# A change to a kernel

A Trainium2 kernel in Tile. Each change is traced through the code before it is run; then its result is given, and at the end why.

## The inputs

From the reference program:

~~~python
kernel_name = 'mk_recurrent_d2_jaxref_r8_923da4'
~~~

The reference program's inputs, by name, type and shape:

~~~text
L0_attn_x: float32 [16, 256, 128]
L0_attn_conv_w: float32 [128, 1, 4]
L0_attn_conv_b: float32 [128]
L0_attn_W_r: float32 [128, 128]
L0_attn_b_r: float32 [128]
L0_attn_W_i: float32 [128, 128]
L0_attn_b_i: float32 [128]
L0_attn_log_a: float32 [128]
L0_attn_W_out: float32 [128, 128]
L0_attn_gamma: float32 [128]
L0_ffn_ln1_g: float32 [128]
L0_ffn_ln1_b: float32 [128]
L0_ffn_w_qkv: float32 [128, 384]
L0_ffn_b_qkv: float32 [384]
L0_ffn_w_o: float32 [128, 128]
L0_ffn_b_o: float32 [128]
L0_ffn_ln2_g: float32 [128]
L0_ffn_ln2_b: float32 [128]
L0_ffn_gate_w: float32 [128, 8]
L0_ffn_gate_b: float32 [8]
L0_ffn_W1: float32 [8, 128, 512]
L0_ffn_b1: float32 [8, 512]
L0_ffn_W2: float32 [8, 512, 128]
L0_ffn_b2: float32 [8, 128]
L1_attn_qkv_w: float32 [384, 128]
L1_attn_q_norm_w: float32 [8]
L1_attn_q_norm_b: float32 [8]
L1_attn_k_norm_w: float32 [8]
L1_attn_k_norm_b: float32 [8]
L1_attn_proj_w: float32 [128, 128]
L1_attn_proj_b: float32 [128]
L1_ffn_w_gate: float32 [352, 128]
L1_ffn_w_up: float32 [352, 128]
L1_ffn_w_down: float32 [128, 352]
~~~

## The kernel

This version passes the check below.

~~~python
from contextlib import ExitStack
import numpy as np
import concourse.bass as bass
import concourse.tile as tile
from concourse import mybir
from concourse._compat import with_exitstack
from concourse.masks import make_identity
F32 = mybir.dt.float32
U32 = mybir.dt.uint32
AF = mybir.ActivationFunctionType
ALU = mybir.AluOpType
AX = mybir.AxisListType
P = 128
D = 128
B = 16
L = 256
NTOK = B * L
TB = 512
NBLK = NTOK // TB
NT = TB // P
NS = TB // L
H = 16
DK = D // H
E = 8
DFF = 512
NFC = DFF // P
I1 = 352
SCALE = DK ** (-0.5)
V_CONVW, V_CONVB, V_BR, V_BI, V_LOGA = 0, 4, 5, 6, 7
V_LN1G, V_LN1B, V_BQ, V_BK, V_LN2G, V_LN2B = 8, 9, 10, 11, 12, 13
V_QNW, V_QNB, V_KNW, V_KNB = 14, 15, 16, 17
V_B1 = 18
V_B2 = V_B1 + E * NFC
NV = V_B2 + E
R_GAMMA, R_BV, R_BO, R_PB, R_GB = 0, 128, 256, 384, 512
NR = 520
W_R, W_I, W_OUT, W_QKV, W_O, W_QKV1, W_P1, W_GATE = 0, 128, 256, 384, 768, 896, 1280, 1408
NW = 1416
C_MASK, C_OH, C_IOTA = 0, 4, 4 + 8 * P
NC = C_IOTA + 8
@with_exitstack
def recurrent_block_kernel(
    ctx: ExitStack,
    tc: tile.TileContext,
    x: bass.AP,
    vecs: bass.AP,
    rows: bass.AP,
    wmat: bass.AP,
    w1: bass.AP,
    w2: bass.AP,
    wgu: bass.AP,
    wdn: bass.AP,
    consts: bass.AP,
    out: bass.AP,
):
    nc = tc.nc
    cp = ctx.enter_context(tc.tile_pool(name="cp", bufs=1))
    p1 = ctx.enter_context(tc.tile_pool(name="p1", bufs=1))
    p2 = ctx.enter_context(tc.tile_pool(name="p2", bufs=2))
    sm = ctx.enter_context(tc.tile_pool(name="sm", bufs=3))
    p3 = ctx.enter_context(tc.tile_pool(name="p3", bufs=3))
    psum = ctx.enter_context(tc.tile_pool(name="psum", bufs=8, space=bass.MemoryType.PSUM))
    def bank(name):
        return psum.tile([P, TB], F32, tag="bank", name=name)
    xbs = {}
    def load_x(i):
        xbs[i] = p2.tile([P, NT, D], F32, tag="xb", name=f"xb{i}")
        nc.sync.dma_start(
            out=xbs[i], in_=x[i * TB : (i + 1) * TB, :].rearrange("(t p) d -> p t d", p=P)
        )
    load_x(0)
    vec = cp.tile([P, NV], F32, name="vec")
    nc.scalar.dma_start(out=vec, in_=vecs)
    wm = cp.tile([P, NW], F32, name="wm")
    nc.sync.dma_start(out=wm[:, :W_QKV], in_=wmat[:, :W_QKV])
    nc.sync.dma_start(out=wm[:, W_QKV:], in_=wmat[:, W_QKV:])
    cst = cp.tile([P, NC], F32, name="cst")
    nc.scalar.dma_start(out=cst, in_=consts)
    row = cp.tile([P, NR], F32, name="row")
    nc.scalar.dma_start(out=row, in_=rows.partition_broadcast(P))
    ident = cp.tile([P, P], F32, name="ident")
    make_identity(nc, ident)
    neghalf = cp.tile([P, 1], F32, name="neghalf")
    nc.gpsimd.memset(neghalf, -0.5)
    w1s = cp.tile([P, E, DFF], F32, name="w1s")
    w2s = cp.tile([P, E, NFC, D], F32, name="w2s")
    for e in range(0, E, 2):
        nc.gpsimd.dma_start(
            out=w1s[:, e : e + 2, :], in_=w1[e : e + 2].rearrange("e d f -> d e f")
        )
        nc.gpsimd.dma_start(
            out=w2s[:, e : e + 2], in_=w2[e : e + 2].rearrange("e (c p) d -> p e c d", p=P)
        )
    def v(c, n=1):
        return vec[:, c : c + n]
    def oh(j):
        return cst[:, C_OH + j * P : C_OH + (j + 1) * P]
    def bc(ap, k):
        return ap.unsqueeze(2).to_broadcast([ap.shape[0], ap.shape[1], k])
    def bt(ap, k):
        return ap.unsqueeze(1).to_broadcast([ap.shape[0], k, ap.shape[1]])
    def inv_sqrt(dst, src, mul, eps):
        nc.gpsimd.tensor_scalar(dst, src, mul, eps, ALU.mult, ALU.add)
        nc.gpsimd.tensor_tensor(dst, dst, neghalf.to_broadcast(list(dst.shape)), ALU.pow)
    def normalize(dst, src, eps, name):
        st = sm.tile([P, NT, 6], F32, tag="st", name=f"st_{name}")
        mv = sm.tile([P, NT, 2], F32, tag="mv", name=f"mv_{name}")
        rstd = sm.tile([P, NT], F32, tag="rstd", name=f"rstd_{name}")
        for t in range(NT):
            nc.vector.bn_stats(st[:, t, :], src[:, t, :])
        for t in range(NT):
            nc.vector.bn_aggr(mv[:, t, :], st[:, t, :])
        inv_sqrt(rstd, mv[:, :, 1], 1.0, eps)
        for t in range(NT):
            nc.vector.tensor_scalar(
                dst[:, t, :], src[:, t, :], mv[:, t, 0:1], rstd[:, t : t + 1], ALU.subtract, ALU.mult
            )
    def transposed(src, name):
        pt = bank(f"pt_{name}")
        for t in range(NT):
            nc.tensor.transpose(pt[:, t * P : (t + 1) * P], src[:, t, :], ident)
        return pt
    def fp4(src, n, name, parts=P):
        nb = n // 16
        am = sm.tile([P, nb], F32, tag=f"q_am{n}", name=f"am_{name}", bufs=1)[:parts]
        rs = sm.tile([P, nb], F32, tag=f"q_rs{n}", name=f"rs_{name}", bufs=1)[:parts]
        sg = p1.tile([P, n], F32, tag="q_sg", name=f"sg_{name}")[:parts]
        y = p1.tile([P, n], F32, tag="q_y", name=f"y_{name}")[:parts]
        t = p1.tile([P, n], F32, tag="q_t", name=f"t_{name}")[:parts]
        c = p1.tile([P, n], F32, tag="q_c", name=f"c_{name}")[:parts]
        def blocks(ap):
            return ap.rearrange("p (b k) -> p b k", k=16)
        nc.scalar.activation(y, src, AF.Abs)
        nc.scalar.activation(sg, src, AF.Sign)
        nc.vector.tensor_reduce(am, blocks(src), AX.X, ALU.max, apply_absolute_value=True)
        nc.vector.tensor_scalar(am, am, 1.0 / 6.0, 1e-12, ALU.mult, ALU.max)
        nc.vector.reciprocal(rs, am)
        nc.vector.tensor_scalar(am, am, 0.5, None, ALU.mult)
        nc.gpsimd.tensor_tensor(blocks(y), blocks(y), bc(rs, 16), ALU.mult)
        nc.vector.tensor_scalar(t, y, 5.0, 2.0, ALU.is_gt, ALU.mult)
        nc.vector.scalar_tensor_tensor(t, y, 3.5, t, ALU.is_gt, ALU.add)
        nc.vector.scalar_tensor_tensor(t, y, 2.5, t, ALU.is_gt, ALU.add)
        nc.vector.tensor_scalar(c, y, 1.75, None, ALU.is_gt)
        nc.vector.scalar_tensor_tensor(c, y, 1.25, c, ALU.is_gt, ALU.add)
        nc.vector.scalar_tensor_tensor(c, y, 0.75, c, ALU.is_gt, ALU.add)
        nc.vector.scalar_tensor_tensor(c, y, 0.25, c, ALU.is_gt, ALU.add)
        nc.vector.scalar_tensor_tensor(t, t, 2.0, c, ALU.mult, ALU.add)
        nc.gpsimd.tensor_tensor(t, t, sg, ALU.mult)
        nc.gpsimd.tensor_tensor(blocks(t), blocks(t), bc(am, 16), ALU.mult)
        return t
    def attention(qT, kTm, vx, name):
        on = p1.tile([P, NT, D], F32, tag="on", name=f"on_{name}")
        steps = [(b, jp, g, qc) for b in range(NS) for jp in range(2) for g in range(4) for qc in range(2)]
        pes, pTs, pos = {}, {}, {}
        def weights(n):
            b, jp, g, qc = steps[n]
            o, r = b * L, 32 * g
            ps = bank(f"ps_{name}{n}").rearrange("p (j k) -> p j k", j=2)
            nc.tensor.matmul(
                ps,
                qT[r : r + 32, o + qc * P : o + (qc + 1) * P],
                kTm[r : r + 32, 2 * jp : 2 * jp + 2, o : o + L],
                start=True,
                stop=True,
            )
            nmx = sm.tile([P, 2], F32, tag="nmx", name=f"nmx_{name}{n}", bufs=6)
            nc.vector.tensor_reduce(nmx, ps, AX.X, ALU.max, negate=True)
            pes[n] = p3.tile([P, 2, L], F32, tag="pe", name=f"pe_{name}{n}")
            for jj in range(2):
                nc.scalar.activation(pes[n][:, jj, :], ps[:, jj, :], AF.Exp, bias=nmx[:, jj : jj + 1])
        def turn(n):
            b, jp, g, qc = steps[n]
            if qc == 0:
                pTs[n // 2] = p2.tile([P, 2, 2, 2, P], F32, tag="pT", name=f"pT_{name}{n}")
            pT = pTs[n // 2]
            pe = pes.pop(n)
            pt = bank(f"pt_{name}{n}").rearrange("p (j c q) -> p j c q", j=2, c=2)
            for jj in range(2):
                for kc in range(2):
                    nc.tensor.transpose(pt[:, jj, kc, :], pe[:, jj, kc * P : (kc + 1) * P], ident)
            if n % 3 == 2:
                nc.scalar.copy(pT[:, :, :, qc, :], pt)
            else:
                nc.vector.tensor_copy(pT[:, :, :, qc, :], pt)
        def sums(m):
            b, jp, g, _ = steps[2 * m]
            if g == 0:
                pos[m // 4] = bank(f"po_{name}{m}").rearrange("p (j q) -> p j q", j=2)
            po = pos[m // 4]
            pT = pTs.pop(m)
            for jj in range(2):
                for kc in range(2):
                    nc.tensor.matmul(
                        po[32 * g : 32 * g + 32, jj, :],
                        vx[:, 2 * b + kc, 4 * g + 2 * jp + jj, :],
                        pT[:, jj, kc].rearrange("p c q -> p (c q)"),
                        start=(kc == 0),
                        stop=(kc == 1),
                    )
        def divide(k):
            b, jp = divmod(k, 2)
            oTs = p1.tile([P, 2, 2, P], F32, tag="oTs", name=f"oTs_{name}{k}")
            nc.vector.tensor_copy(oTs.rearrange("p j c q -> p j (c q)"), pos.pop(k))
            pq = bank(f"pq_{name}{k}").rearrange("p (j c m) -> p j c m", j=2, c=2)
            for jj in range(2):
                for qc in range(2):
                    nc.tensor.transpose(pq[:, jj, qc, :], oTs[:, jj, qc, :], ident)
            pqv = pq.rearrange("p j c (g m) -> p j (c g) m", m=32)
            rd = sm.tile([P, 2, 8], F32, tag="rd", name=f"rd_{name}{k}")
            nc.vector.reciprocal(rd, pqv[:, :, :, DK])
            onv = on[:, 2 * b : 2 * b + 2, :].rearrange("p c (g j d) -> p j c g d", g=4, j=4)
            for jj in range(2):
                nc.vector.tensor_tensor(
                    onv[:, 2 * jp + jj],
                    pqv[:, jj, :, :DK].rearrange("p (c g) d -> p c g d", c=2),
                    bc(rd[:, jj, :], DK).rearrange("p (c g) d -> p c g d", c=2),
                    ALU.mult,
                )
        for n in range(len(steps) + 6):
            if n < len(steps):
                weights(n)
            if 0 <= n - 2 < len(steps):
                turn(n - 2)
            if n >= 4 and n % 2 == 0 and (n - 4) // 2 < len(steps) // 2:
                sums((n - 4) // 2)
            if n >= 12 and (n - 12) % 8 == 0:
                divide((n - 12) // 8)
        return on
    def masked_keys(kb, add, name):
        kTm = p1.tile([P, 4, TB], F32, tag="kTm", name=f"kTm_{name}")
        for j in range(4):
            m = cst[:, C_MASK + j : C_MASK + j + 1]
            for s in range(NS):
                nc.gpsimd.tensor_scalar(
                    kTm[:, j, s * L : (s + 1) * L],
                    kb[:, s * L : (s + 1) * L],
                    add if add is None or isinstance(add, float) else add[:, s : s + 1],
                    m,
                    ALU.add,
                    ALU.mult,
                )
        return kTm
    la = cp.tile([P, 6], F32, name="la")
    z = v(V_LOGA)
    nc.scalar.activation(la[:, 0:1], z, AF.Abs)
    nc.scalar.activation(la[:, 0:1], la[:, 0:1], AF.Exp, scale=-1.0)
    nc.vector.tensor_scalar(la[:, 1:2], la[:, 0:1], 1.0, None, ALU.add)
    nc.vector.tensor_scalar(la[:, 2:3], la[:, 1:2], 1.0, None, ALU.subtract)
    nc.vector.tensor_sub(la[:, 2:3], la[:, 0:1], la[:, 2:3])
    nc.vector.reciprocal(la[:, 3:4], la[:, 1:2])
    nc.vector.tensor_mul(la[:, 2:3], la[:, 2:3], la[:, 3:4])
    nc.scalar.activation(la[:, 4:5], la[:, 1:2], AF.Ln)
    nc.vector.tensor_add(la[:, 4:5], la[:, 4:5], la[:, 2:3])
    nc.vector.scalar_tensor_tensor(la[:, 5:6], z, 0.0, la[:, 4:5], ALU.min, ALU.subtract)
    c8 = cp.tile([P, 1], F32, name="c8")
    nc.vector.tensor_scalar(c8, la[:, 5:6], 8.0, None, ALU.mult)
    sv = cp.tile([P, 3], F32, name="sv")
    for k, c in enumerate((V_BQ, V_QNW, V_QNB)):
        nc.vector.tensor_scalar(sv[:, k : k + 1], v(c), SCALE, None, ALU.mult)
    wguT = cp.tile([P, 2 * I1], F32, name="wguT")
    wdT = cp.tile([P, 3, D], F32, name="wdT")
    raw_gu = p1.tile([P, 2, 4, D], F32, tag="qk", name="raw_gu")[:88]
    nc.scalar.dma_start(out=raw_gu, in_=wgu.rearrange("(a n p) k -> p a n k", p=88, a=2))
    for a in range(2):
        wq = fp4(raw_gu[:, a].rearrange("p n k -> p (n k)"), 4 * D, f"wgu{a}", parts=88)
        pt = bank(f"ptw{a}")
        for n in range(4):
            nc.tensor.transpose(pt[:, n * 88 : (n + 1) * 88], wq[:, n * D : (n + 1) * D], ident[:88, :88])
        nc.scalar.copy(wguT[:, a * I1 : (a + 1) * I1], pt[:, :I1])
    raw_d = p1.tile([P, I1], F32, tag="qk", name="raw_d")
    nc.scalar.dma_start(out=raw_d, in_=wdn)
    wq = fp4(raw_d, I1, "wdn")
    pt = bank("ptwd")
    CH = [(0, P), (P, P), (2 * P, I1 - 2 * P)]
    for c, (k0, kn) in enumerate(CH):
        nc.tensor.transpose(pt[:kn, c * P : (c + 1) * P], wq[:, k0 : k0 + kn], ident)
        nc.scalar.copy(wdT[:kn, c, :], pt[:kn, c * P : (c + 1) * P])
    vxs = [cp.tile([P, NT, H, 32], F32, name=f"vx{k}") for k in range(2)]
    for vx in vxs:
        nc.gpsimd.memset(vx[:, :, :, DK : DK + 1], 1.0)
        nc.gpsimd.memset(vx[:, :, :, DK + 1 :], 0.0)
    xns, s0s, x2s, x1s, xn1s, s1s = {}, {}, {}, {}, {}, {}
    def recurrence(i):
        xb = xbs[i]
        xn = xns[i] = p2.tile([P, NT, D], F32, tag="xn", name=f"xn{i}")
        normalize(xn, xb, 1e-5, f"a{i}")
        pt = transposed(xn, f"x{i}")
        ptv = pt.rearrange("p (s l) -> p s l", s=NS)
        xpad = p1.tile([P, NS, L + 3], F32, tag="xpad", name=f"xpad{i}")
        nc.gpsimd.memset(xpad[:, :, 0:3], 0.0)
        nc.scalar.copy(xpad[:, :, 3:], ptv)
        xc = p1.tile([P, TB], F32, tag="xc", name=f"xc{i}")
        xcv = xc.rearrange("p (s l) -> p s l", s=NS)
        nc.scalar.activation(xcv, ptv, AF.Identity, bias=v(V_CONVB), scale=v(V_CONVW + 3))
        for j in range(2, -1, -1):
            nc.vector.scalar_tensor_tensor(
                xcv, xpad[:, :, j : j + L], v(V_CONVW + j), xcv, ALU.mult, ALU.add
            )
        gates = []
        for w0, vb, nm in ((W_R, V_BR, "r"), (W_I, V_BI, "i")):
            pg = bank(f"pg{nm}{i}")
            nc.tensor.matmul(pg, wm[:, w0 : w0 + P], xc, start=True, stop=True)
            gt = p1.tile([P, TB], F32, tag=f"gate_{nm}", name=f"gate_{nm}{i}")
            nc.scalar.activation(gt, pg, AF.Sigmoid, bias=v(vb))
            gates.append(gt)
        a, inp = gates
        nc.gpsimd.tensor_tensor(inp, inp, xc, ALU.mult)
        nc.scalar.activation(a, a, AF.Exp, scale=c8)
        bs = p1.tile([P, TB], F32, tag="bs", name=f"bs{i}")
        nc.vector.scalar_tensor_tensor(bs, a, -1.0, a, ALU.mult, ALU.mult)
        nc.vector.tensor_scalar(bs, bs, 1.0, 0.0, ALU.add, ALU.max)
        nc.scalar.activation(bs, bs, AF.Sqrt)
        nc.gpsimd.tensor_tensor(bs, bs, inp, ALU.mult)
        hs = p1.tile([P, TB], F32, tag="hs", name=f"hs{i}")
        for s in range(NS):
            sl = slice(s * L, (s + 1) * L)
            nc.vector.tensor_tensor_scan(hs[:, sl], a[:, sl], bs[:, sl], 0.0, ALU.mult, ALU.add)
        po = bank(f"pout{i}").rearrange("p (t d) -> p t d", t=NT)
        for t in range(NT):
            nc.tensor.matmul(
                po[:, t, :], hs[:, t * P : (t + 1) * P], wm[:, W_OUT : W_OUT + P], start=True, stop=True
            )
        sq = p1.tile([P, NT, D], F32, tag="xc", name=f"sq{i}")
        nc.scalar.activation(sq, po, AF.Square)
        ms = sm.tile([P, NT], F32, tag="ms", name=f"ms{i}")
        nc.vector.tensor_reduce(ms, sq, AX.X, ALU.add)
        inv_sqrt(ms, ms, 1.0 / D, 1e-6)
        s0 = s0s[i] = p2.tile([P, NT, D], F32, tag="s0", name=f"s0{i}")
        for t in range(NT):
            nc.vector.scalar_tensor_tensor(
                s0[:, t, :],
                po[:, t, :],
                ms[:, t : t + 1],
                row[:, R_GAMMA : R_GAMMA + D],
                ALU.mult,
                ALU.mult,
            )
    def gate_attention(i):
        xn = xns.pop(i)
        hp = p1.tile([P, NT, D], F32, tag="hp", name=f"hp{i}")
        normalize(hp, xn, 1e-5, f"b{i}")
        pt = transposed(hp, f"h{i}")
        hT = p1.tile([P, TB], F32, tag="hT", name=f"hT{i}")
        nc.scalar.activation(hT, pt, AF.Identity, bias=v(V_LN1B), scale=v(V_LN1G))
        pq = bank(f"pq{i}")
        nc.tensor.matmul(pq, wm[:, W_QKV : W_QKV + P], hT, start=True, stop=True)
        qT = p1.tile([P, TB], F32, tag="qT", name=f"qT{i}")
        nc.scalar.activation(qT, pq, AF.Identity, bias=sv[:, 0:1], scale=SCALE)
        pk = bank(f"pk{i}")
        nc.tensor.matmul(pk, wm[:, W_QKV + P : W_QKV + 2 * P], hT, start=True, stop=True)
        kb = p1.tile([P, TB], F32, tag="kb", name=f"kb{i}")
        nc.scalar.activation(kb, pk, AF.Identity, bias=v(V_BK))
        kTm = masked_keys(kb, 0.0, f"a{i}")
        pv = bank(f"pv{i}").rearrange("p (t d) -> p t d", t=NT)
        for t in range(NT):
            nc.tensor.matmul(
                pv[:, t, :],
                hT[:, t * P : (t + 1) * P],
                wm[:, W_QKV + 2 * P : W_QKV + 3 * P],
                start=True,
                stop=True,
            )
        vx = vxs[0]
        for t in range(NT):
            nc.vector.tensor_tensor(
                vx[:, t, :, :DK],
                pv[:, t, :].rearrange("p (h d) -> p h d", d=DK),
                row[:, R_BV : R_BV + D].rearrange("p (h d) -> p h d", d=DK),
                ALU.add,
            )
        on = attention(qT, kTm, vx, f"a{i}")
        pt = transposed(on, f"o{i}")
        oT = p1.tile([P, TB], F32, tag="oT", name=f"oT{i}")
        nc.scalar.copy(oT, pt)
        po = bank(f"pwo{i}").rearrange("p (t d) -> p t d", t=NT)
        for t in range(NT):
            nc.tensor.matmul(
                po[:, t, :], oT[:, t * P : (t + 1) * P], wm[:, W_O : W_O + P], start=True, stop=True
            )
        x2 = x2s[i] = p2.tile([P, NT, D], F32, tag="x2", name=f"x2{i}")
        nc.gpsimd.tensor_tensor(x2, xn, bt(row[:, R_BO : R_BO + D], NT), ALU.add)
        nc.vector.tensor_tensor(x2, po, x2, ALU.add)
    def gate_experts(i):
        x2 = x2s.pop(i)
        hp = p1.tile([P, NT, D], F32, tag="hp", name=f"h2p{i}")
        normalize(hp, x2, 1e-5, f"c{i}")
        pt = transposed(hp, f"h2{i}")
        h2T = p2.tile([P, TB], F32, tag="h2T", name=f"h2T{i}")
        nc.scalar.activation(h2T, pt, AF.Identity, bias=v(V_LN2B), scale=v(V_LN2G))
        pl = bank(f"pl{i}")[:, : NT * E].rearrange("p (t e) -> p t e", t=NT)
        for t in range(NT):
            nc.tensor.matmul(
                pl[:, t, :], h2T[:, t * P : (t + 1) * P], wm[:, W_GATE : W_GATE + E], start=True, stop=True
            )
        lg = sm.tile([P, NT, E], F32, tag="lg", name=f"lg{i}")
        nc.vector.tensor_tensor(lg, pl, bt(row[:, R_GB : R_GB + E], NT), ALU.add)
        m8 = sm.tile([P, NT, 8], F32, tag="m8", name=f"m8{i}")
        i8 = sm.tile([P, NT, 8], U32, tag="i8", name=f"i8{i}")
        for t in range(NT):
            nc.vector.max(m8[:, t, :], lg[:, t, :])
            nc.vector.max_index(i8[:, t, :], m8[:, t, :], lg[:, t, :])
        top = sm.tile([P, 2, NT], F32, tag="top", name=f"top{i}")
        nc.vector.tensor_copy(top.rearrange("p k t -> p t k"), i8[:, :, 0:2])
        gw = sm.tile([P, 2, NT], F32, tag="gw", name=f"gw{i}")
        e2 = sm.tile([P, NT], F32, tag="e2", name=f"e2{i}")
        nc.vector.tensor_tensor(e2, m8[:, :, 1], m8[:, :, 0], ALU.subtract)
        nc.scalar.activation(e2, e2, AF.Exp)
        nc.vector.tensor_scalar(gw[:, 1, :], e2, 1.0, None, ALU.add)
        nc.vector.reciprocal(gw[:, 0, :], gw[:, 1, :])
        nc.vector.tensor_tensor(gw[:, 1, :], gw[:, 0, :], e2, ALU.mult)
        ew = sm.tile([P, 2, NT, E], F32, tag="ew", name=f"ew{i}")
        for k in range(2):
            nc.vector.tensor_tensor(
                ew[:, k], bt(cst[:, C_IOTA : C_IOTA + E], NT), bc(top[:, k, :], E), ALU.is_equal
            )
            nc.vector.tensor_tensor(ew[:, k], ew[:, k], bc(gw[:, k, :], E), ALU.mult)
        nc.vector.tensor_tensor(ew[:, 0], ew[:, 0], ew[:, 1], ALU.add)
        pe = bank(f"pe{i}")
        for t in range(NT):
            nc.tensor.transpose(pe[:E, t * P : (t + 1) * P], ew[:, 0, t, :], ident)
        ewT = p1.tile([P, TB], F32, tag="bs", name=f"ewT{i}")
        nc.scalar.copy(ewT[:E, :], pe[:E, :])
        acc = p2.tile([P, TB], F32, tag="acc", name=f"acc{i}")
        for e in range(E):
            hid = [
                p2.tile([P, TB], F32, tag="hid", name=f"hid{i}_{e}{fc}", bufs=6) for fc in range(NFC)
            ]
            for fc in range(NFC):
                ph = bank(f"ph{i}_{e}{fc}")
                nc.tensor.matmul(ph, w1s[:, e, fc * P : (fc + 1) * P], h2T, start=True, stop=True)
                b1 = v(V_B1 + e * NFC + fc)
                if fc % 2:
                    nc.vector.tensor_scalar(hid[fc], ph, b1, 0.0, ALU.add, ALU.max)
                else:
                    nc.scalar.activation(hid[fc], ph, AF.Relu, bias=b1)
            pw = bank(f"pw{i}_{e}")
            nc.tensor.matmul(pw, oh(e)[:E, :], ewT[:E, :], start=True, stop=True)
            ewB = p2.tile([P, TB], F32, tag="ewB", name=f"ewB{i}_{e}")
            nc.scalar.copy(ewB, pw)
            pm = bank(f"pm{i}_{e}")
            for fc in range(NFC):
                nc.tensor.matmul(
                    pm, w2s[:, e, fc, :], hid[fc], start=(fc == 0), stop=(fc == NFC - 1)
                )
            part = acc if e == 0 else p2.tile([P, TB], F32, tag="part", name=f"part{i}_{e}")
            nc.vector.scalar_tensor_tensor(part, pm, v(V_B2 + e), ewB, ALU.add, ALU.mult)
            if e:
                nc.gpsimd.tensor_tensor(acc, acc, part, ALU.add)
        pt = bank(f"ptmoe{i}").rearrange("p (t d) -> p t d", t=NT)
        for t in range(NT):
            nc.tensor.transpose(pt[:, t, :], acc[:, t * P : (t + 1) * P], ident)
        g0 = p1.tile([P, NT, D], F32, tag="g0", name=f"g0{i}")
        nc.vector.tensor_tensor(g0, pt, x2, ALU.add)
        nc.scalar.activation(g0, g0, AF.Silu)
        nc.gpsimd.tensor_tensor(g0, g0, s0s.pop(i), ALU.mult)
        x1 = x1s[i] = p2.tile([P, NT, D], F32, tag="x1", name=f"x1{i}")
        nc.vector.tensor_tensor(x1, xbs.pop(i), g0, ALU.add)
    def attention_1(i):
        x1 = x1s[i]
        xn1 = xn1s[i] = p1.tile([P, NT, D], F32, tag="xn1", name=f"xn1{i}")
        normalize(xn1, x1, 1e-5, f"d{i}")
        pt = transposed(xn1, f"y{i}")
        xnT = p1.tile([P, TB], F32, tag="hT", name=f"xnT{i}")
        nc.scalar.copy(xnT, pt)
        vx = vxs[1]
        qk = p1.tile([P, NT, 2 * D], F32, tag="qk", name=f"qk{i}")
        for t in range(NT):
            pq = bank(f"pqkv{i}_{t}")[:, : 3 * D]
            nc.tensor.matmul(
                pq, xnT[:, t * P : (t + 1) * P], wm[:, W_QKV1 : W_QKV1 + 3 * D], start=True, stop=True
            )
            nc.scalar.copy(qk[:, t, :], pq[:, : 2 * D])
            nc.vector.tensor_copy(
                vx[:, t, :, :DK], pq[:, 2 * D :].rearrange("p (h d) -> p h d", d=DK)
            )
        nh = NT * 2 * H
        qkh = qk.rearrange("p t (h d) -> p (t h) d", d=DK)
        mu = sm.tile([P, nh], F32, tag="mu", name=f"mu{i}", bufs=2)
        nc.vector.tensor_reduce(mu, qkh, AX.X, ALU.add)
        nc.vector.tensor_scalar(mu, mu, 1.0 / DK, None, ALU.mult)
        nc.gpsimd.tensor_tensor(qkh, qkh, bc(mu, DK), ALU.subtract)
        sqk = p1.tile([P, NT * 2 * D], F32, tag="sqk", name=f"sqk{i}")
        nc.scalar.activation(sqk, qk.rearrange("p t c -> p (t c)"), AF.Square)
        va = sm.tile([P, nh], F32, tag="va", name=f"va{i}", bufs=2)
        nc.vector.tensor_reduce(va, sqk.rearrange("p (h d) -> p h d", d=DK), AX.X, ALU.add)
        nc.vector.tensor_scalar(va, va, 1.0 / DK, 1e-5, ALU.mult, ALU.add)
        nc.scalar.activation(va, va, AF.Sqrt)
        nc.vector.reciprocal(va, va)
        nc.gpsimd.tensor_tensor(qkh, qkh, bc(va, DK), ALU.mult)
        pt = transposed(qk[:, :, :D], f"q{i}")
        qT = p1.tile([P, TB], F32, tag="qT", name=f"q1T{i}")
        nc.scalar.activation(qT, pt, AF.Identity, bias=sv[:, 2:3], scale=sv[:, 1:2])
        pt = transposed(qk[:, :, D:], f"k{i}")
        kb = p1.tile([P, TB], F32, tag="kb", name=f"k1b{i}")
        nc.scalar.activation(kb, pt, AF.Identity, bias=v(V_KNB), scale=v(V_KNW))
        km = sm.tile([P, NS], F32, tag="km", name=f"km{i}")
        nc.vector.tensor_reduce(km, kb.rearrange("p (s l) -> p s l", s=NS), AX.X, ALU.add)
        nc.vector.tensor_scalar(km, km, -1.0 / L, None, ALU.mult)
        kTm = masked_keys(kb, km, f"b{i}")
        on = attention(qT, kTm, vx, f"b{i}")
        pt = transposed(on, f"p{i}")
        oT = p1.tile([P, TB], F32, tag="oT", name=f"o1T{i}")
        nc.scalar.copy(oT, pt)
        po = bank(f"pp{i}").rearrange("p (t d) -> p t d", t=NT)
        for t in range(NT):
            nc.tensor.matmul(
                po[:, t, :], oT[:, t * P : (t + 1) * P], wm[:, W_P1 : W_P1 + P], start=True, stop=True
            )
        s1 = s1s[i] = p1.tile([P, NT, D], F32, tag="s1", name=f"s1{i}")
        nc.vector.tensor_tensor(s1, po, bt(row[:, R_PB : R_PB + D], NT), ALU.add)
    def feed_forward(i):
        xn1 = xn1s.pop(i)
        xq = fp4(xn1.rearrange("p t d -> p (t d)"), TB, f"x{i}")
        pt = transposed(xq.rearrange("p (t d) -> p t d", t=NT), f"xq{i}")
        xqT = p1.tile([P, TB], F32, tag="oT", name=f"xqT{i}")
        nc.scalar.copy(xqT, pt)
        g1 = p1.tile([P, NT, D], F32, tag="g0", name=f"g1{i}")
        pd = bank(f"pd{i}").rearrange("p (t d) -> p t d", t=NT)
        for t2 in range(NT // 2):
            hh = p2.tile([P, 2, I1], F32, tag="hh", name=f"hh{i}_{t2}")
            for tt in range(2):
                t = 2 * t2 + tt
                pu = [bank(f"pu{i}_{t}{a}")[:, :I1] for a in range(2)]
                for a in range(2):
                    nc.tensor.matmul(
                        pu[a],
                        xqT[:, t * P : (t + 1) * P],
                        wguT[:, a * I1 : (a + 1) * I1],
                        start=True,
                        stop=True,
                    )
                nc.scalar.activation(hh[:, tt, :], pu[0], AF.Silu)
                nc.vector.tensor_tensor(hh[:, tt, :], hh[:, tt, :], pu[1], ALU.mult)
            hq = fp4(hh.rearrange("p t f -> p (t f)"), 2 * I1, f"h{i}_{t2}")
            for tt in range(2):
                t = 2 * t2 + tt
                pt = bank(f"pth{i}_{t}")[:, : 3 * P].rearrange("p (c q) -> p c q", c=3)
                hqT = p2.tile([P, 3, P], F32, tag="hqT", name=f"hqT{i}_{t}")
                for c, (k0, kn) in enumerate(CH):
                    nc.tensor.transpose(pt[:kn, c, :], hq[:, tt * I1 + k0 : tt * I1 + k0 + kn], ident)
                nc.scalar.copy(hqT[:, 0:2, :], pt[:, 0:2, :])
                nc.scalar.copy(hqT[: CH[2][1], 2, :], pt[: CH[2][1], 2, :])
                for c, (k0, kn) in enumerate(CH):
                    nc.tensor.matmul(
                        pd[:, t, :], hqT[:kn, c, :], wdT[:kn, c, :], start=(c == 0), stop=(c == 2)
                    )
        nc.scalar.activation(g1, pd, AF.Silu)
        nc.gpsimd.tensor_tensor(g1, g1, s1s.pop(i), ALU.mult)
        ob = p1.tile([P, NT, D], F32, tag="ob", name=f"ob{i}")
        nc.vector.tensor_tensor(ob, x1s.pop(i), g1, ALU.add)
        nc.sync.dma_start(
            out=out[i * TB : (i + 1) * TB, :].rearrange("(t p) d -> p t d", p=P), in_=ob
        )
    for i in range(-1, NBLK):
        if i < 0:
            recurrence(0)
        else:
            attention_1(i)
        if i + 1 < NBLK:
            gate_attention(i + 1)
        if i >= 0:
            feed_forward(i)
        if i + 2 < NBLK:
            load_x(i + 2)
            recurrence(i + 2)
        if i + 1 < NBLK:
            gate_experts(i + 1)
def _consts():
    c = np.zeros((P, NC), np.float32)
    p = np.arange(P)
    for j in range(4):
        c[:, C_MASK + j] = (p // DK) % 4 == j
    for j in range(8):
        c[:, C_OH + j * P : C_OH + (j + 1) * P] = (p % 32 == j)[:, None]
    c[:, C_IOTA:] = np.arange(8)
    return c
def kernel(**inputs):
    import concourse.bacc as bacc
    from concourse.bass_utils import run_bass_kernel_spmd
    n = {k: np.asarray(a) for k, a in inputs.items()}
    l0 = {k[8:]: a for k, a in n.items() if k.startswith("L0_attn_")}
    f0 = {k[7:]: a for k, a in n.items() if k.startswith("L0_ffn_")}
    l1 = {k[8:]: a for k, a in n.items() if k.startswith("L1_attn_")}
    f1 = {k[7:]: a for k, a in n.items() if k.startswith("L1_ffn_")}
    shape = l0["x"].shape
    def col(a):
        return a.reshape(-1, 1)
    vecs = np.concatenate(
        [
            l0["conv_w"].reshape(D, 4),
            col(l0["conv_b"]),
            col(l0["b_r"]),
            col(l0["b_i"]),
            col(l0["log_a"]),
            col(f0["ln1_g"]),
            col(f0["ln1_b"]),
            col(f0["b_qkv"][:D]),
            col(f0["b_qkv"][D : 2 * D]),
            col(f0["ln2_g"]),
            col(f0["ln2_b"]),
            col(np.tile(l1["q_norm_w"], H)),
            col(np.tile(l1["q_norm_b"], H)),
            col(np.tile(l1["k_norm_w"], H)),
            col(np.tile(l1["k_norm_b"], H)),
            f0["b1"].reshape(E * NFC, P).T,
            f0["b2"].T,
        ],
        axis=1,
    )
    rows = np.concatenate(
        [l0["gamma"], f0["b_qkv"][2 * D :], f0["b_o"], l1["proj_b"], f0["gate_b"]]
    )
    wmat = np.concatenate(
        [
            l0["W_r"].T,
            l0["W_i"].T,
            l0["W_out"].T,
            f0["w_qkv"],
            f0["w_o"],
            l1["qkv_w"].T,
            l1["proj_w"].T,
            f0["gate_w"],
        ],
        axis=1,
    )
    arrays = {
        "x": l0["x"].reshape(NTOK, D),
        "vecs": vecs,
        "rows": rows,
        "wmat": wmat,
        "w1": f0["W1"],
        "w2": f0["W2"],
        "wgu": np.concatenate([f1["w_gate"], f1["w_up"]], axis=0),
        "wdn": f1["w_down"],
        "consts": _consts(),
    }
    arrays = {f"in_{k}": np.ascontiguousarray(a) for k, a in arrays.items()}
    nc = bacc.Bacc("TRN2", target_bir_lowering=False, num_devices=1)
    args = [nc.dram_tensor(k, a.shape, F32, kind="ExternalInput").ap() for k, a in arrays.items()]
    args.append(nc.dram_tensor("out_x", (NTOK, D), F32, kind="ExternalOutput").ap())
    with tile.TileContext(nc) as tc:
        recurrent_block_kernel(tc, *args)
    r = run_bass_kernel_spmd(nc, [arrays], core_ids=[0])
    return r.results[0]["out_x"].reshape(shape)
~~~

## The check

Each version is built for the chip and then run in the instruction-level simulator with its race detector on. The run must end, and the outputs must be finite and agree with the reference within bounds. A version can fail by a data race, a semaphore race, a deadlock, NaN or inf, wrong values, a read of memory that it has not written, or a refusal by the build. The simulator fills memory that was never written with NaN and refuses most reads of bytes that still belong to an earlier tile. Tile gives a tile its slot at its first write; tiles of one tag take their slots in the order in which the code first writes them, while other ready work may be reordered; a deadlock over slots is found when the kernel is built.

## Change 1, to the kernel above

~~~diff
--- before.py
+++ after.py
@@ -296,6 +296,7 @@
             nc.vector.scalar_tensor_tensor(
                 xcv, xpad[:, :, j : j + L], v(V_CONVW + j), xcv, ALU.mult, ALU.add
             )
+        yield
         gates = []
         for w0, vb, nm in ((W_R, V_BR, "r"), (W_I, V_BI, "i")):
             pg = bank(f"pg{nm}{i}")
@@ -303,6 +304,7 @@
             gt = p1.tile([P, TB], F32, tag=f"gate_{nm}", name=f"gate_{nm}{i}")
             nc.scalar.activation(gt, pg, AF.Sigmoid, bias=v(vb))
             gates.append(gt)
+        yield
         a, inp = gates
         nc.gpsimd.tensor_tensor(inp, inp, xc, ALU.mult)
         nc.scalar.activation(a, a, AF.Exp, scale=c8)
@@ -315,6 +317,7 @@
         for s in range(NS):
             sl = slice(s * L, (s + 1) * L)
             nc.vector.tensor_tensor_scan(hs[:, sl], a[:, sl], bs[:, sl], 0.0, ALU.mult, ALU.add)
+        yield
         po = bank(f"pout{i}").rearrange("p (t d) -> p t d", t=NT)
         for t in range(NT):
             nc.tensor.matmul(
@@ -325,6 +328,7 @@
         ms = sm.tile([P, NT], F32, tag="ms", name=f"ms{i}")
         nc.vector.tensor_reduce(ms, sq, AX.X, ALU.add)
         inv_sqrt(ms, ms, 1.0 / D, 1e-6)
+        yield
         s0 = s0s[i] = p2.tile([P, NT, D], F32, tag="s0", name=f"s0{i}")
         for t in range(NT):
             nc.vector.scalar_tensor_tensor(
@@ -422,6 +426,8 @@
         nc.scalar.copy(ewT[:E, :], pe[:E, :])
         acc = p2.tile([P, TB], F32, tag="acc", name=f"acc{i}")
         for e in range(E):
+            if e:
+                yield
             hid = [
                 p2.tile([P, TB], F32, tag="hid", name=f"hid{i}_{e}{fc}", bufs=6) for fc in range(NFC)
             ]
@@ -511,12 +517,14 @@
     def feed_forward(i):
         xn1 = xn1s.pop(i)
         xq = fp4(xn1.rearrange("p t d -> p (t d)"), TB, f"x{i}")
+        yield
         pt = transposed(xq.rearrange("p (t d) -> p t d", t=NT), f"xq{i}")
         xqT = p1.tile([P, TB], F32, tag="oT", name=f"xqT{i}")
         nc.scalar.copy(xqT, pt)
         g1 = p1.tile([P, NT, D], F32, tag="g0", name=f"g1{i}")
         pd = bank(f"pd{i}").rearrange("p (t d) -> p t d", t=NT)
         for t2 in range(NT // 2):
+            yield
             hh = p2.tile([P, 2, I1], F32, tag="hh", name=f"hh{i}_{t2}")
             for tt in range(2):
                 t = 2 * t2 + tt
@@ -531,7 +539,9 @@
                     )
                 nc.scalar.activation(hh[:, tt, :], pu[0], AF.Silu)
                 nc.vector.tensor_tensor(hh[:, tt, :], hh[:, tt, :], pu[1], ALU.mult)
+            yield
             hq = fp4(hh.rearrange("p t f -> p (t f)"), 2 * I1, f"h{i}_{t2}")
+            yield
             for tt in range(2):
                 t = 2 * t2 + tt
                 pt = bank(f"pth{i}_{t}")[:, : 3 * P].rearrange("p (c q) -> p c q", c=3)
@@ -544,6 +554,7 @@
                     nc.tensor.matmul(
                         pd[:, t, :], hqT[:kn, c, :], wdT[:kn, c, :], start=(c == 0), stop=(c == 2)
                     )
+        yield
         nc.scalar.activation(g1, pd, AF.Silu)
         nc.gpsimd.tensor_tensor(g1, g1, s1s.pop(i), ALU.mult)
         ob = p1.tile([P, NT, D], F32, tag="ob", name=f"ob{i}")
@@ -551,20 +562,30 @@
         nc.sync.dma_start(
             out=out[i * TB : (i + 1) * TB, :].rearrange("(t p) d -> p t d", p=P), in_=ob
         )
+    def together(*stages):
+        marks = []
+        for k, (stage, steps) in enumerate(stages):
+            marks += [((n + 0.5) / steps, k) for n in range(steps)]
+        for _, k in sorted(marks):
+            next(stages[k][0], None)
+        for stage, _ in stages:
+            for _ in stage:
+                pass
+    def vector_stages(i):
+        if i >= 0:
+            yield from feed_forward(i)
+        if i + 2 < NBLK:
+            load_x(i + 2)
+            yield from recurrence(i + 2)
+    together((recurrence(0), 1))
     for i in range(-1, NBLK):
-        if i < 0:
-            recurrence(0)
-        else:
+        if i >= 0:
             attention_1(i)
         if i + 1 < NBLK:
             gate_attention(i + 1)
-        if i >= 0:
-            feed_forward(i)
-        if i + 2 < NBLK:
-            load_x(i + 2)
-            recurrence(i + 2)
-        if i + 1 < NBLK:
-            gate_experts(i + 1)
+            together((gate_experts(i + 1), E), (vector_stages(i), 16))
+        else:
+            together((vector_stages(i), 1))
 def _consts():
     c = np.zeros((P, NC), np.float32)
     p = np.arange(P)
~~~

### Trace

1. The hunks in order.
 - `recurrence`: four `yield`s, after the conv, after the gates, after the scan that fills `hs`, and after `ms`. Tags in play include `xc`, `gate_r`, `gate_i`, `bs`, `hs`, `s0` and `bank`.
 - `gate_experts`: `if e: yield`, seven in all. Tags include `bs` (as `ewT`), `acc`, `hid`, `ewB`, `part`, `g0` and `bank`.
 - `feed_forward`: `yield`s around `fp4`, `hh`, `hq` and the tail. Tags include `oT`, `g0`, `hh`, `q_*`, `hqT` and `bank`.
 - `together` and `vector_stages` are new; the driver loop interleaves `gate_experts(i + 1)` with `vector_stages(i)`. No shape or index changes.

2. Do the generators run to their ends? `together` calls `next(stages[k][0], None)` in mark order, then drains every stage with `for _ in stage`. `together((recurrence(0), 1))` takes one step and drains the rest. `vector_stages(7)` yields only from `feed_forward(7)`, since 9 is not below 8. Every stage is emitted in full.

3. Do the dictionaries hold their keys at each read? `x2s.pop(i + 1)` follows `gate_attention(i + 1)`. `s0s.pop(i + 1)` follows a `recurrence(i + 1)` drained one iteration earlier. `xn1s`, `s1s` and `x1s` are filled by `attention_1(i)` and earlier experts. `load_x(i + 2)` stands before `recurrence(i + 2)`. No name is read before its writer.

4. Emission order for i = -1, the first `together` with two stages. Expert marks are (n + 0.5)/8: 0.0625, 0.1875, 0.3125, up to 0.9375. Vector marks are (n + 0.5)/16: 0.03125, 0.09375, 0.15625, 0.21875, 0.28125. Since i is negative, the vector stage has only `load_x(1)` and the five pieces of `recurrence(1)`. The code is therefore emitted as:
 - conv of 1;
 - expert setup of 0 with e = 0, including `nc.scalar.copy(ewT[:E, :], pe[:E, :])`;
 - gates of 1;
 - `bs1` and `hs1`;
 - e = 1;
 - `pout1`, `sq`, `ms`;
 - `s01`;
 - e = 2 to e = 7.

5. Which bufs=1 tags are now live in both stages? `xc` and `sq` belong to `recurrence` alone. `hp` is used by the expert setup only inside this overlap. `g0` is shared, but for i ≥ 0 `g1` is written at vector step 9, mark 0.53, and the experts' `g0` only in their final step at 0.9375. `g1`'s last readers are already emitted in step 9, so that sequence is clean.

6. The remaining one is `bs`: `bs = p1.tile([P, TB], F32, tag="bs", ...)` and `ewT = p1.tile([P, TB], F32, tag="bs", ...)`, in a pool of one buffer. Does `ewT0` die before `bs1` is first written? Its readers are `nc.tensor.matmul(pw, oh(e)[:E, :], ewT[:E, :], ...)` for every e from 0 to 7. The first write of `bs1`, `nc.vector.scalar_tensor_tensor(bs, a, -1.0, a, ...)`, is emitted with seven of those reads still to come. The slot passes to `bs1` only after the `pw0_7` matmul. Tracked releases therefore make this a wait, not an overwrite.

7. Can that wait be met, since other ready work may be reordered past it? The matmuls for e = 2 to 7 take no data from `recurrence(1)`. Through slots they might. All PSUM tiles come from `psum.tile([P, TB], F32, tag="bank", name=name)`, one tag with 8 slots, whose first writes keep code order. In that order:
 - e = 1 writes `ph0_10` to `ph0_13`, `pw0_1`, `pm0_1`;
 - then `pout1`;
 - then `ph0_20` and everything later, `pw0_2` to `pw0_7` included.

8. The first write of `pout1` is the matmul reading `hs[:, t * P : (t + 1) * P]`. `hs1` comes from `tensor_tensor_scan(hs[:, sl], a[:, sl], bs[:, sl], ...)`, which reads `bs1`. The chain closes:
 - `pout1` needs `hs1`, hence `bs1`;
 - `bs1` needs the slot of `ewT0`;
 - `ewT0` needs the `pw0_2` to `pw0_7` matmuls;
 - each of those must first write a `bank` tile that comes after `pout1` in tag order.

 Eight free banks do not help, because the order of the tag, not the number of slots, holds `ph0_20` back. Nothing in the chain depends on timing.

9. Is a middle trip any different? For i ≥ 0, `feed_forward` gives eight yields, so step 9 holds its tail plus the conv, step 10 the gates, step 11 `bs` at 10.5/16 = 0.656, and step 12 `pout` at 0.719. Experts e = 0 to 4 precede `bs`, e = 5 at 0.6875 precedes `pout`, and e = 6, 7 follow. Two readers of `ewT` remain behind `pout`, so the same cycle stands through i = 5. For i = 6 there is no `recurrence(8)`, so that trip is free of it. Before the change `recurrence(i + 2)` ended before `gate_experts(i + 1)` began, so `bs` and `ewT` never overlapped.

10. The other overlaps. `pd` is held from vector step 2 to step 9 while many banks pass; in the passing code 12 banks (eight `pu`, four `pth`) were already taken during its life, so the tag's slots are reused as they come free. `xb`, `xn` and `s0` have two buffers: `recurrence(i + 2)` replaces index i, whose last readers were emitted an iteration earlier. The `sm` statistics `st`, `mv` and `rstd` have three buffers and short lives. The engines and operands of the instructions are unchanged.

11. Weighing: one fault, certain on every schedule and met at the first interleaved pair, is the cycle `bs1` → `ewT0` → `pw0_2..7` → bank order → `pout1` → `bs1`. No value is computed wrongly before it, and slot tracking turns the overlap into a wait rather than a race. The forecast is that the build will find a slot deadlock.

Verdict before the run: it deadlocks (chance of passing: 4 in 100).

### Result

The version deadlocked.

~~~text
DeadlockException: Deadlock detected!
Tile xb2_2833 (needed by I-2834, InstDMACopy from kernel.py::68) is waiting for a slot of tag 'xb' of pool 'p2' (bufs=2); all of that tag's slots are held by xb0_73, xb1_894.
Tile xpad3_4622 (needed by I-4623, InstMemset from kernel.py::290) is waiting for a slot of tag 'xpad' of pool 'p1' (bufs=1); all of that tag's slots are held by xpad2_2858.
Tile bs1_1028 (needed by I-1029, InstTensorScalarPtr from kernel.py::312) is waiting for a slot of tag 'bs' of pool 'p1' (bufs=1); all of that tag's slots are held by ewT0_989.
If the tiles on a line above must be live at the same time, raise bufs= for their tag or give some of them another tag.
  line 662, in kernel: with tile.TileContext(nc) as tc:
~~~

## Trying a fix

Steps 6 to 8 found it: `bs1_1028`, the message's third line, waits for the one `bs` slot, held by `ewT0_989`. The `xb2` and `xpad3` waits follow. `ewT` needs a slot idle throughout the overlap; `kb` is one, and costs no space.

~~~diff
--- before.py
+++ after.py
@@ -423,5 +423,5 @@
         for t in range(NT):
             nc.tensor.transpose(pe[:E, t * P : (t + 1) * P], ew[:, 0, t, :], ident)
-        ewT = p1.tile([P, TB], F32, tag="bs", name=f"ewT{i}")
+        ewT = p1.tile([P, TB], F32, tag="kb", name=f"ewT{i}")
         nc.scalar.copy(ewT[:E, :], pe[:E, :])
         acc = p2.tile([P, TB], F32, tag="acc", name=f"acc{i}")
~~~

`kb` is read last in `masked_keys`, before the overlap, and written next in `attention_1`, after all experts are emitted, so `ewT` never overlaps another tile of that tag. `bs` then serves `recurrence` alone. No slot count or space total grows. In emission order the other shared tags, `g0`, `bank`, `xb`, `s0` and `x1`, stay within their buffers. The remaining risk is a fault hidden behind the deadlock; a pass is expected. Chance of passing: 92 in 100.

The patched version passed the check.

The run bears out that sharing `bs` held up the build: one changed tag lets the interleaved version pass in the simulator, though the patched version was not run on a chip. The patch cures the fault, keeps every `yield` and gives up no overlap. Data already ordered `ewT` after that block's `masked_keys`, and the next `kb` after the experts, through `x1`. The try's list of other shared tags leaves out `st`, `mv` and `rstd`, which both stages take through `normalize`; each such call is emitted whole inside one step, so their three slots suffice. The printed code shows no other tag to mend.

## Why change 1 failed

The deciding rule comes from the check: a slot is given at the first write, and tiles of one tag are first written in code order. When all slots of a tag are held, some holder must therefore reach its last reader without needing, through data or write order, the tile that waits for the slot. Before the change, each `recurrence` was emitted whole before the next `gate_experts`, so tiles of the shared tag never overlapped. The message shows the `bs` link; the `bank` link comes from the code.

On a chip. The build stops while the instructions are being ordered, so no program exists and nothing reaches a chip.

The trace in hindsight. The forecast of a slot deadlock was right, and by the true cause. Steps 6 to 8 decided it.

Step 10 is false at "`pd` is held from vector step 2 to step 9" and at "12 banks (eight `pu`, four `pth`) were already taken during its life". A slot is taken at the first write, and the first `pd` matmul follows `pth{i}_0`, in vector step 5. After it come three `pth` and four `pu`, seven banks. Nothing in the verdict rested on this.

The recounted marks and the order in steps 4 and 9 hold. The result and the pass of the patched version settle the part that `bs` and `ewT` play. That trips i = 0 to 5 would also have locked rests on the code alone, since the failing build named only the first pair.

To carry over. When two stages that ran one after the other are interleaved, list every tag they share and check whether every holder's last reader must wait, through data or through any tag's write order, on the tile waiting for the slot.
